# A change to a kernel

A Trainium2 kernel in raw Bass. Each change is traced through the code before it is run; then its result is given, and at the end why.

## The inputs

From the reference program:

~~~python
kernel_name = 'mk_gnn_ffn_d1_gnn_r32_635c2d'
~~~

The reference program's inputs, by name, type and shape:

~~~text
x: float32 [10000, 512]
src: int32 [5000]
dst: int32 [5000]
edge_type_2: int32 [5000]
L0_gnn_basis1: float32 [30, 512, 512]
L0_gnn_att1: float32 [2, 30]
L0_gnn_gate_w1: float32 [2, 512, 1]
L0_gnn_root1: float32 [512, 512]
L0_gnn_bias1: float32 [512]
L0_gnn_basis2: float32 [30, 512, 512]
L0_gnn_att2: float32 [2, 30]
L0_gnn_gate_w2: float32 [2, 512, 1]
L0_gnn_root2: float32 [512, 512]
L0_gnn_bias2: float32 [512]
L0_ffn_gate_w: float32 [8, 512]
L0_ffn_gate_b: float32 [8]
L0_ffn_sw1: float32 [2, 64, 512]
L0_ffn_sb1: float32 [2, 64]
L0_ffn_sw2: float32 [2, 512, 64]
L0_ffn_sb2: float32 [2, 512]
L0_ffn_rw1: float32 [8, 64, 512]
L0_ffn_rb1: float32 [8, 64]
L0_ffn_rw2: float32 [8, 512, 64]
L0_ffn_rb2: float32 [8, 512]
~~~

## The kernel

This version passes the check below. Parts that the changes do not touch are left out, as marked.

~~~python
from contextlib import ExitStack
import concourse.bass as bass
from concourse import mybir
F32 = mybir.dt.float32
F32R = mybir.dt.float32r
I32 = mybir.dt.int32
I16 = mybir.dt.int16
ALU = mybir.AluOpType
ACT = mybir.ActivationFunctionType
AX_X = mybir.AxisListType.X
P = 128
EPS = 1e-5
class Pos:
    def __init__(self, k, i=None, step=0):
        self.k, self.i, self.step = k, i, step
    def __add__(self, n):
        return Pos(self.k + n, self.i, self.step)
    def times(self, a, b=0):
        c = a * self.k + b
        return c if self.i is None else self.i * (a * self.step) + c
    def div(self, n):
        assert self.step % n == 0
        return Pos(self.k // n, self.i, self.step // n)
    def mod(self, n):
        assert self.step % n == 0
        return self.k % n
def wait(eng, sem, value):
    if not isinstance(value, int) or value > 0:
        eng.wait_ge(sem, value)
def gnn_moe_kernel(nc, x, src, dst, etype, basis, att, gate_w, root, bias,
                   moe_gate_wT, moe_gate_b, w1T, sb1, rb1, w2T, sb2, rb2, out):
    N, H = x.shape
    E = src.shape[0]
    KC = H // P
    QT = 4
    NB = basis[0].shape[0]
    R = att[0].shape[0]
    NE = rb1.shape[0]
    FH = w1T.shape[1]
    FC = FH // P
    NT = N // P + 1
    TAIL = N - P
    NG = NT // 2
    assert N % P and NT == 2 * NG + 1 and NT % 8 == 7
    PW = 2 * P
    NPAIR = (E + R * (PW - 1)) // PW
    ET = 2 * NPAIR
    assert NPAIR % 2 == 1
    ER, EC = 125, E // 125
    ISUB = 120 // NB
    BP = NB * ISUB
    BMAIN = BP // 16 * 16
    CS = P // 4
    EARLY = 28
    TURN_AT, REPEATS_AT, W_SPLIT_AT = 34, 42, [68, 64]
    LEADS = {19: -4, 15: -3, 11: -2, 0: -1}
    TRASH = N
    NQ = N // (4 * P) + 1
    QLAST = 3
    LATE, LATE2 = 5, 11
    NA, NC = NT - LATE, NT - LATE2
# ... lines 62 to 64 left out
    SA, SB, SL, SC, SD, SE = "A", "B", "late A", "C", "D", "late C"
    FORMED = [0, 2]
    y1 = nc.dram_tensor("y1", (N + PW, H), F32, kind="Internal").ap()
    z = nc.dram_tensor("z", (N + PW, H), F32, kind="Internal").ap()
    records = nc.dram_tensor("records", (P * ET + P * EC, 2), I32, kind="Internal").ap()
    src_rows = nc.dram_tensor("src_rows", (ET, P), I16, kind="Internal").ap()
    w_dram = [nc.dram_tensor(f"w_dram{l}", (R * ISUB, P, H), F32, kind="Internal").ap() for l in range(2)]
    ctx = ExitStack()
    with ctx:
        base = nc.sbuf_base + (-nc.sbuf_base) % 64
        top = [base]
        def place(name, shape, dt=F32, at=None):
            size = 2 if dt == I16 else 4
            for n in shape[1:]:
                size *= n
            if at is None:
                at = top[0]
                top[0] = at + size + (-size) % 32
            return nc.alloc_sbuf_tensor_at(name, shape, dt, offset=at), at + size + (-size) % 32
        def sb(name, shape, dt=F32):
            return place(name, shape, dt)[0]
# ... lines 86 to 88 left out
        before = sb("before", [P, P])
# ... lines 90 to 216 left out
        bank = [ctx.enter_context(nc.psum_tensor(f"bank{i}", [P, 512], F32)) for i in range(8)]
        tpb, outb, wb, cnt = bank[0:2], bank[2:4], bank[4:6], bank[6]
        downb = [*wb, *tpb]
        def sem(name):
            return ctx.enter_context(nc.semaphore(name))
# ... lines 222 to 279 left out
        s_qag = sem("group_mean_and_variance")
        s_qrs = sem("group_rstd")
        s_rt = sem("router_step")
        s_stw = sem("expert_weights_loaded")
# ... lines 284 to 288 left out
        s_xr = [sem(f"x_loaded{i}") for i in range(2)]
        s_zx = sem("z_plus_x")
        s_qst = sem("group_stats")
        s_qn = sem("group_normalised")
# ... lines 293 to 312 left out
        def wait_apart(eng, sem, value):
            wait(eng, sem, value)
            if not isinstance(value, int):
                eng.sem_inc(s_apart[0 if eng.engine == mybir.EngineType.DVE else 1], 1)
        def phase_of(S):
            for name, t0, t1 in ((SA, 0, NA), (SL, NA, NT), (SC, 0, NC), (SE, NC, NT)):
                if START[name] + t0 <= S < START[name] + t1:
                    return name, S - START[name]
            return None, 0
        START = {SA: A0, SB: B0, SL: L0 - NA, SC: C0, SD: D0, SE: E0 - NC}
        NODES_BEFORE = {SA: 0, SL: 0, SC: NT, SE: NT}
        PAIRS_BEFORE = {SB: 0, SD: NPAIR}
        LAYER = {SA: 0, SB: 0, SL: 0, SC: 1, SD: 1, SE: 1}
        LAST = {SA: NA - 1, SC: NC - 1}
        STORES = [[(n // 2 + 1 - i) // 2 for i in range(2)] for n in (NA, NC)]
        def stored(i, layer):
            return 16 * sum(STORES[l][i] for l in range(layer + 1))
        def buffer_free(i, gg):
            return gg.div(2).times(16, 16 * (STORES[0][i] - (NG + 1) // 2) if gg.k > NG else 0)
        class Step:
            def __init__(self, phase, t):
                self.phase, self.t = phase, t
                self.layer = LAYER[phase]
                self.T = t + START[phase]
                self.n = t + NODES_BEFORE[phase]
                self.g = t.div(2)
                self.gg = t.div(2) + (NG + 1) * self.layer
        class Pair:
            def __init__(self, phase, u):
                self.phase, self.u = phase, u
                self.layer = LAYER[phase]
                self.T = START[phase] + 2 * u
                self.U = PAIRS_BEFORE[phase] + u
                self.e = 2 * self.U
                self.two = 2 * (self.U % 2)
                self.own = 1 - u % 2
        def scattered(eng, layer):
            for j in range(2):
                eng.wait_ge(s_scat[j], 16 * NPAIR * (layer + 1))
        def pair_at(phase, u):
            return Pair(phase, u) if 0 <= u < NPAIR else None
        def later(st, ahead):
            if st.t.i is not None:
                return Step(st.phase, st.t + ahead)
            name, k = phase_of(st.T.k + ahead)
            return Step(name, Pos(k)) if name == st.phase else None
        def lead_in(st):
            left = LAST[st.phase] - st.t.k if st.phase in LAST else -1
            if st.t.i is None and left in LEADS:
                return (SB if st.phase == SA else SD), LEADS[left]
            return None
# ... lines 364 to 373 left out
        LATE_DMAS = (LATE + 1) // 2
        def chunk_end(layer):
            return 2 * (CS - FORMED[layer])
        def w_step(st):
            if st.phase not in LAST or st.t.mod(2) == 0 or (st.t.i is None and st.t.k >= chunk_end(st.layer)):
                return None
            return st.t.div(2) + (FORMED[st.layer] + CS * st.layer)
        def pair_rows(table, g, tiles):
            if tiles == 1:
                return table[TAIL:N, :].rearrange("(p j) d -> p j d", j=1)
            pairs = table[0:2 * P * NG, :].rearrange("(g p j) d -> g p j d", p=P, j=2)
            if g.i is None:
                return pairs[g.k]
            return pairs[bass.ds(g.times(1), 1)].rearrange("g p j d -> p (g j) d")
        late_steps = [Step(SL, Pos(t)) for t in range(NA, NT)]
        late2_steps = [Step(SE, Pos(t)) for t in range(NC, NT)]
        LATE2_PAIRS = range(NC // 2, NG)
        def late2_buffer(g):
            k = (g - NC // 2) % 4
            return (yout[:, k % 2, :, :], k) if k < 2 else ((xn_a, late_out)[k - 2][:, :, :], k)
        def late2_added(eng):
            for k in range(5):
                eng.wait_ge(s_late2[k], 16 * (len(LATE2_PAIRS[k::4]) if k < 4 else 1))
        def is_tail(st):
            return st.t.i is None and st.t.k == NT - 1
        def walk_groups(eng, group):
            for q in range(4):
                group(Pos(q))
            with eng.Fori(1, NQ // 4 - 1) as i:
                for k in range(4):
                    group(Pos(k, i, 4))
            for q in range(NQ - 4, NQ):
                group(Pos(q))
        def tiles_of(q):
            return QLAST if q.i is None and q.k == NQ - 1 else QT
        def missing(q):
            return q.i is None and q.k >= NQ
        block = ctx.enter_context(nc.Block())
        @block.sync
        def _(sp):
            def load_pair(phase, g):
                gg = g + (NG + 1) * LAYER[phase]
                tiles = 1 if g.i is None and g.k == NG else 2
                table = x if phase == SA else y1
                sp.dma_start(xin[:, gg.mod(4), 0:tiles, :], pair_rows(table, g, tiles)).then_inc(s_xin[gg.mod(4)], 16)
            def load_basis(layer, c):
                rows = basis[layer].rearrange("b (s i) o -> (b s) i o", s=ISUB)
                sl = slice(4 * c.k, 4 * c.k + 4) if c.i is None else bass.ds(c.times(4), 4)
                cg = c + CS * layer
                for q in (slice(0, BMAIN), slice(BMAIN, BP)):
                    sp.dma_start(basis_t[q, cg.mod(2), :, :], rows[q, sl, :]).then_inc(s_bin[cg.mod(2)], 16)
# ... lines 425 to 473 left out
            def store_pair(phase, g):
                gg = g + (NG + 1) * LAYER[phase]
                tiles = 1 if g.i is None and g.k == NG else 2
                n = g.times(2, tiles + NODES_BEFORE[phase])
                wait(sp, s_y, n)
                table = y1 if phase == SA else z
                assert tiles == 2
                sp.dma_start(pair_rows(table, g, tiles), yout[:, gg.mod(2), 0:tiles, :]).then_inc(s_ystore[gg.mod(2)], 16)
            def zero_late_rows(layer):
                for table, r in zero_rows[layer]:
                    n = min(P, N + PW - r)
                    sp.dma_start(table[r:r + n, :], zeros[0:n, :]).then_inc(s_zero_rows, 16)
            def flush_stores(phase):
                store_pair(phase, Pos(LAST[phase] // 2))
            def load_experts():
                sp.wait_ge(s_mm, D0)
                sp.dma_start(stage_w1[:], w1T.rearrange("(k p) f -> p k f", p=P)).then_inc(s_stw, 16)
                sp.dma_start(stage_w2[:], w2T.rearrange("(c p) d -> p c d", p=P)).then_inc(s_stw, 16)
# ... lines 492 to 523 left out
            def q_rows(table, q):
                if q.i is None and q.k == NQ - 1:
                    return table[N - QLAST * P:N, :].rearrange("(p j) d -> p j d", j=QLAST)
                groups = table[0:QT * P * (NQ - 1), :].rearrange("(q p j) d -> q p j d", p=P, j=QT)
                if q.i is None:
                    return groups[q.k]
                return groups[bass.ds(q.times(1), 1)].rearrange("q p j d -> p (q j) d")
            def q_tiles(q):
                return QLAST if q.i is None and q.k == NQ - 1 else QT
            def load_group(q):
                if q.i is None and q.k >= NQ:
                    return
                load_z(q)
                load_x(q)
            def load_z(q):
                n = q_tiles(q)
                wait(sp, s_ost[q.mod(4)], q.div(4).times(16))
                sp.dma_start(zr[:, q.mod(4), 0:n, :], q_rows(z, q)).then_inc(s_zin[q.mod(4)], 16)
            def load_x(q):
                n = q_tiles(q)
                wait(sp, s_zx, q.times(1, -1))
                sp.dma_start(xr[:, q.mod(2), 0:n, :], q_rows(x, q)).then_inc(s_xr[q.mod(2)], 16)
            def store_group(q):
                n = q_tiles(q)
                wait(sp, s_oe, q.times(QT, n))
                if n != QT:
                    sp.wait_ge(s_ost[(q.k - 1) % 4], 16 * ((q.k - 1) // 4 + 1))
                sp.dma_start(q_rows(out, q), zr[:, q.mod(4), 0:n, :]).then_inc(s_ost[q.mod(4)], 16)
# ... lines 552 to 563 left out
            def group(q):
                if q.i is not None or q.k > 0:
                    store_group(q + (-1))
                load_group(q + 3)
            walk_groups(sp, group)
            store_group(Pos(NQ - 1))
            for i in range(4):
                sp.wait_ge(s_ost[i], 16 * (NQ // 4))
        @block.gpsimd
        def _(pool):
            pool.memset(ident[:], 0.0).then_inc(s_pool, 1)
            pool.memset(ones[:], 1.0).then_inc(s_pool, 1)
            pool.memset(zeros[:], 0.0).then_inc(s_pool, 1)
            pool.memset(fill_rec[:], 0).then_inc(s_pool, 1)
            pool.iota(e_iota[:], [[1, EC]], base=0, channel_multiplier=EC,
                      allow_small_or_imprecise_dtypes=True).then_inc(s_pool, 1)
            pool.iota(t_iota[:], [[1, NPAIR + 1]], base=0, channel_multiplier=0,
                      allow_small_or_imprecise_dtypes=True).then_inc(s_pool, 1)
            pool.iota(trash_f[:].rearrange("p (u j) -> p u j", j=2), [[0, NPAIR], [P, 2]], base=TRASH, channel_multiplier=1,
                      allow_small_or_imprecise_dtypes=True).then_inc(s_pool, 1)
            pool.memset(lo_row[:], 1.0).then_inc(s_pool, 1)
            pool.memset(minus_half[:], -0.5)
            pool.memset(b2lo[:], 0.0).then_inc(s_pool, 1)
            pool.memset(b2[:], 0.0).then_inc(s_pool, 1)
            pool.wait_ge(s_pool, 10)
            pool.affine_select(out=ident[:], in_=ident[:], compare_op=ALU.not_equal, fill=1.0, base=0,
                               pattern=[[-1, P]], channel_multiplier=1).then_inc(s_pool, 1)
            pool.affine_select(out=lower[:], in_=ones[:], compare_op=ALU.is_gt, fill=0.0, base=0,
                               pattern=[[-1, P]], channel_multiplier=1).then_inc(s_pool, 1)
            pool.affine_select(out=before[:], in_=ones[:], compare_op=ALU.is_gt, fill=0.0, base=0,
                               pattern=[[1, P]], channel_multiplier=-1).then_inc(s_pool, 1)
            pool.iota(fill_rec[:, :, 0].rearrange("p (u j) -> p u j", j=2), [[0, NPAIR], [P, 2]], base=TRASH,
                      channel_multiplier=1).then_inc(s_pool, 1)
            pool.affine_select(out=lo_row[:], in_=lo_row[:], compare_op=ALU.is_ge, fill=0.0, base=-NR2,
                               pattern=[[0, 1]], channel_multiplier=1).then_inc(s_pool, 1)
            pool.wait_ge(s_pool, 15)
            pool.affine_select(out=lo_row[:], in_=lo_row[:], compare_op=ALU.is_ge, fill=0.0, base=2 * NR2 - 1,
                               pattern=[[0, 1]], channel_multiplier=-1).then_inc(s_pool, 1)
            picks = b2lo[:, :].rearrange("p (e f) -> p e f", f=64)
            pool.affine_select(out=picks, in_=picks, compare_op=ALU.not_equal, fill=1.0, base=0,
                               pattern=[[-1, NE], [0, 64]], channel_multiplier=1).then_inc(s_pool, 1)
            pool.wait_ge(s_pool, 17)
            pool.affine_select(out=picks, in_=picks, compare_op=ALU.not_equal, fill=1.0, base=-2 * NR2,
                               pattern=[[-1, NE], [0, 64]], channel_multiplier=1).then_inc(s_pool, 1)
            pool.wait_ge(s_pool, 18)
            pool.tensor_copy(sel[:], picks).then_inc(s_pool, 1)
            pool.memset(e_rec[:], 0).then_inc(s_pool, 1)
            pool.iota(e_pos[:], [[1, EC]], base=P * ET, channel_multiplier=EC).then_inc(s_pool, 1)
            pool.wait_ge(s_pool, 21)
            pool.sem_inc(s_const, 1)
            for l in range(2):
                for r in range(R):
                    pool.dma_start(att_c[:, l, r:r + 1],
                                   att[l][r].rearrange("(b a) -> b a", a=1).to_broadcast([NB, ISUB])
                                   .rearrange("b (s a) -> b s a", a=1)).then_inc(s_recl, 16)
            def rstd_of(r, m, mean, var, key, index, done):
                n = r.shape[-1]
                pool.tensor_scalar(r, var, EPS, None, ALU.add).then_inc(key, 1)
                wait(pool, key, index.times(2, 1))
                pool.tensor_tensor(r, r, minus_half[:, 0:n], ALU.pow).then_inc(key, 1)
                wait_apart(pool, key, index.times(2, 2))
                for i in range(n):
                    ins = pool.tensor_scalar(m[:, i:i + 1], mean[:, i:i + 1], r[:, i:i + 1], -1.0, ALU.mult, ALU.mult)
                ins.then_inc(done, 1)
            def pair_rstd(g):
                s, n = g.mod(4), 1 if g.i is None and g.k == NG else 2
                wait_apart(pool, s_ag, g.times(2, n))
                rstd_of(rstd[:, s, 0:n], nmr[:, s, 0:n], mv[:, s, 0:n, 0], mv[:, s, 0:n, 1], s_rs,
                        g, s_stat)
            for g in range(4):
                pair_rstd(Pos(g))
            pool.wait_ge(s_fill, 16)
            pool.wait_ge(s_pos, 1)
            for g in range(EC // 4):
                pair_rstd(Pos(4 + g))
                for c in range(4 * g, 4 * g + 4):
                    pool.indirect_dma_start(out=records, in_=e_rec[:, c, :], in_offset=None,
                                            out_offset=bass.IndirectOffsetOnAxis(ap=e_pos[:, c:c + 1], axis=0))\
                        .then_inc(s_rec, 16)
            pairs_done = 4 + EC // 4
            pair_rstd(Pos(pairs_done))
            pool.wait_ge(s_rec, 16 * EC)
            rec = fill_rec
            pool.dma_start(rec[:], records[0:P * ET, :].rearrange("(p t) c -> p t c", p=P)).then_inc(s_recl, 16)
            pair_rstd(Pos(pairs_done + 1))
            pool.wait_ge(s_recl, 16 * (2 * R + 1))
            pool.tensor_copy(src_slot[:], rec[:, :, 0]).then_inc(s_slots, 1)
            pool.tensor_copy(dst_slot[:], rec[:, :, 1]).then_inc(s_slots, 1)
            turn_g = TURN_AT // 2 + 3
            for g in range(pairs_done + 2, turn_g):
                pair_rstd(Pos(g))
            pool.wait_ge(s_row16, 1)
            pool.dma_start(src_rows, src_row16[:]).then_inc(s_srow, 16)
            pair_rstd(Pos(turn_g))
            pool.wait_ge(s_srow, 16)
            pool.wait_ge(s_rooth, 2)
            pool.wait_ge(s_rootl, 2)
            pool.dma_start(row_src[:],
                           src_rows.rearrange("(a t) p -> a (t p)", a=1).to_broadcast([P, ET * P])).then_inc(s_srcb, 16)
            def gather(pr):
                for e, t in ((pr.e, 2 * pr.u), (pr.e + 1, 2 * pr.u + 1)):
                    wait(pool, s_xn, e - 5)
                    pool.indirect_dma_start(out=gx[:, e % 6, :], out_offset=None, in_=x if pr.phase == SB else y1,
                                            in_offset=bass.IndirectOffsetOnAxis(ap=dst_slot[:, t:t + 1], axis=0))\
                        .then_inc(s_gx[e % 6], 16)
            def scatter(pr):
                if pr.u == 0:
                    if pr.phase == SB:
                        pool.wait_ge(s_sidx, 1)
                    pool.wait_ge(s_zero_rows, 16 * sum(len(zero_rows[l]) for l in range(pr.layer + 1)))
                    for i in range(2):
                        pool.wait_ge(s_ystore[i], stored(i, pr.layer))
                for j in range(2):
                    wait(pool, s_scat[j], 16 * pr.U)
                for e, t in ((pr.e, 2 * pr.u), (pr.e + 1, 2 * pr.u + 1)):
                    pool.wait_ge(s_msg, e + 1)
                    pool.indirect_dma_start(out=y1 if pr.phase == SB else z,
                                            out_offset=bass.IndirectOffsetOnAxis(ap=scat_slot[:, t:t + 1], axis=0),
                                            in_=msg[:, e % 4, :], in_offset=None, compute_op=ALU.add)\
                        .then_inc(s_scat[e % 2], 16)
            def edge_root(pr):
                r = erstd[:, pr.two:pr.two + 2, 0]
                pool.wait_ge(s_ers, pr.U + 1)
                pool.tensor_tensor(r, r, minus_half[:, 0:2], ALU.pow).then_inc(s_erp, 1)
            def ahead(phase, u):
                a4, a5 = pair_at(phase, u + 4), pair_at(phase, u + 5)
                if a5 and a5.u > 2:
                    gather(a5)
                if phase == SB and a4:
                    edge_root(a4)
            def edges(phase):
                for u in range(NPAIR):
                    if u:
                        scatter(Pair(phase, u - 1))
                    ahead(phase, u)
                scatter(Pair(phase, NPAIR - 1))
            first_g = turn_g + 1
            for left, u in LEADS.items():
                last_g = min(NG, (NA - 1 - left + 3) // 2) if left else NG
                for g in range(first_g, last_g + 1):
                    if u == -4 and g == last_g:
                        for v in range(3):
                            gather(Pair(SB, v))
                    pair_rstd(Pos(g))
                first_g = last_g + 1
                ahead(SB, u)
            edges(SB)
            scattered(pool, 0)
            for g in range(NA // 2, NG):
                pool.wait_ge(s_y, 2 * g + 2)
                pool.dma_start(pair_rows(y1, Pos(g), 2), yout[:, g % 2, :, :], accum_op=ALU.add).then_inc(s_late, 16)
            pool.wait_ge(s_y, NT)
            again = P - N % P
            pool.dma_start(y1[TAIL + again:N, :], xn_e[again:P, 0, :], accum_op=ALU.add).then_inc(s_late, 16)
            pool.wait_ge(s_late, 16 * LATE_DMAS)
            for u in range(3):
                gather(Pair(SD, u))
            for u in range(-4, 0):
                ahead(SD, u)
            edges(SD)
            scattered(pool, 1)
            def add_late2(g):
                rows, k = late2_buffer(g)
                pool.wait_ge(s_y, NT + 2 * g + 2)
                pool.dma_start(pair_rows(z, Pos(g), 2), rows, accum_op=ALU.add).then_inc(s_late2[k], 16)
            def group(q):
                if not missing(q + 3):
                    add_x(q + 3)
                if not missing(q + 2):
                    group_rstd(q + 2)
            def group_rstd(q):
                s, n = q.mod(2), tiles_of(q)
                wait_apart(pool, s_qag, q.times(QT, n))
                rstd_of(qrstd[:, s, 0:n], qnmr[:, s, 0:n], qmv[:, s, 0:n, 0], qmv[:, s, 0:n, 1], s_qrs,
                        q, s_qst)
            def add_x(q):
                n = tiles_of(q)
                wait(pool, s_zin[q.mod(4)], q.div(4).times(16, 16))
                wait(pool, s_xr[q.mod(2)], q.div(2).times(16, 16))
                zq = zr[:, q.mod(4), 0:n, :]
                pool.tensor_tensor(zq, zq, xr[:, q.mod(2), 0:n, :], ALU.add).then_inc(s_zx, 1)
            for g in LATE2_PAIRS[:4]:
                add_late2(g)
            group_rstd(Pos(0))
            add_x(Pos(1))
            for g in LATE2_PAIRS[4:]:
                add_late2(g)
            pool.wait_ge(s_y, 2 * NT)
            pool.dma_start(z[TAIL + again:N, :], scratch[again:P, :], accum_op=ALU.add).then_inc(s_late2[4], 16)
            group_rstd(Pos(1))
            pool.wait_ge(s_cw3, 1)
            add_x(Pos(2))
            walk_groups(pool, group)
        @block.scalar
        def _(act):
            act.wait_ge(s_root[0], 16)
            act.activation(root1h[:], stage0[:], ACT.Copy).then_inc(s_rooth, 1)
            def norm(st):
                par, j = st.gg.mod(4), st.t.mod(2)
                wait(act, s_stat, st.gg.times(1, 1))
                if st.phase == SL and st.t.k < NA + 2:
                    wait(act, s_tp, st.t.k - 1)
                else:
                    wait(act, s_tp, st.T.times(1, -1))
                act.activation(xn_a[:, st.t.mod(2), :], xin[:, par, j, :], ACT.Identity,
                               bias=nmr[:, par, j:j + 1], scale=rstd[:, par, j:j + 1]).then_inc(s_norm, 1)
            def hi(st):
                wait(act, s_tp, st.T.times(1, 1))
                wait(act, s_mm, st.T.times(1, -1))
                s = st.T.mod(2)
                f = ACT.Relu if st.layer else ACT.Copy
                act.activation(th_a[:, s, :], tpb[s][:], f).then_inc(s_hi, 1)
            def edge_hi(pr):
                for b in range(2):
                    wait(act, s_tp, pr.T + b + 1)
                    wait(act, s_mm, pr.T - 2)
                    act.activation(th[pr.own][:, b, :], tpb[(pr.T + b) % 2][:], ACT.Copy).then_inc(s_hi, 1)
            def edge_xn(pr):
                for e in (pr.e, pr.e + 1):
                    s = e % 4
                    wait(act, s_el, e - 3)
                    if pr.phase == SB:
                        wait(act, s_est, pr.U + 1)
                        act.activation(xn_e[:, s, :], gx[:, e % 6, :], ACT.Identity, bias=enmr[:, s, :],
                                       scale=erstd[:, s, :]).then_inc(s_xn, 1)
                    else:
                        wait(act, s_gx[e % 6], 16 * (e // 6 + 1))
                        if pr.u == 0:
                            act.wait_ge(s_late, 16 * LATE_DMAS)
                        act.activation(xn_e[:, s, :], gx[:, e % 6, :], ACT.Relu).then_inc(s_xn, 1)
            def edge_gated(pr):
                s = pr.two
                wait(act, s_gate, pr.e + 2)
                act.activation(gate[:, s:s + 2], logit[:, s:s + 2], ACT.Sigmoid).then_inc(s_sig, 1)
                wait(act, s_sig, pr.U + 1)
                if pr.u:
                    wait(act, s_tp, pr.T)
                for j in range(2):
                    act.activation(eh[:, j, :], xn_e[:, s + j, :], ACT.Copy, scale=gate[:, s + j:s + j + 1]).then_inc(s_eh, 1)
            def message(pr, j):
                e = pr.e + j
                wait(act, s_mm, pr.T + j + 1)
                wait(act, s_scat[j], 16 * (pr.U - 1))
                act.activation(msg[:, e % 4, :], outb[(pr.T + j) % 2][:], ACT.Copy).then_inc(s_msg, 1)
            def w_evac(c):
                u = c.div(2)
                wait(act, s_w, c.times(1, 1))
                if c.mod(2) == 0:
                    wait(act, s_wst[u.mod(2)], u.div(2).times(64))
                act.activation(wevac[:, u.mod(2), c.mod(2), :], wb[c.mod(2)][:], ACT.Copy).then_inc(s_wv, 1)
            def w_hi(layer, m):
                act.wait_ge(s_wl, 32 * (layer + 1))
                act.activation(wrh[:, m, :], wrl[:, m, :].bitcast(F32), ACT.Copy).then_inc(s_wh, 1)
            def expert_hi(n):
                act.wait_ge(s_stw, 32)
                o, i = (w1h, stage_w1) if n < FC else (w2h, stage_w2)
                m = slice(512 * (n % FC), 512 * (n % FC) + 512)
                o, i = (t[:].rearrange("p k f -> p (k f)")[:, m] for t in (o, i))
                act.activation(o, i, ACT.Copy).then_inc(s_ewh, 1)
            def pair_step(phase, u):
                a1, a2, a3 = (pair_at(phase, u + n) for n in (1, 2, 3))
                if u > 0:
                    message(Pair(phase, u - 1), 1)
                if a1:
                    edge_hi(a1)
                if a2:
                    edge_gated(a2)
                if a3:
                    edge_xn(a3)
                if u >= 0:
                    message(Pair(phase, u), 0)
                if phase == SD and u >= NPAIR - 5:
                    expert_hi(u - (NPAIR - 5))
            def step(st):
                a1, a2 = later(st, 1), later(st, 2)
                lead = lead_in(st)
                if a1:
                    hi(a1)
                if a2 and st.phase == SA:
                    norm(a2)
                elif st.phase == SA:
                    norm(Step(SL, st.t + 2))
                c = w_step(st)
                if c is not None:
                    w_evac(c)
                if st.t.i is None:
                    if st.phase == SA and st.t.k == 1:
                        act.wait_ge(s_root[1], 16)
                        act.activation(root2h[:], stage1[:], ACT.Copy).then_inc(s_rooth, 1)
                    if 0 <= st.t.k - W_SPLIT_AT[st.layer] < R * ISUB // 2:
                        for m in range(2):
                            w_hi(st.layer, 2 * (st.t.k - W_SPLIT_AT[st.layer]) + m)
                if lead:
                    pair_step(*lead)
            norm(Step(SA, Pos(0)))
            norm(Step(SA, Pos(1)))
            hi(Step(SA, Pos(0)))
            walk(act, SA, step)
            for u in range(NPAIR):
                pair_step(SB, u)
            hi(late_steps[0])
            message(Pair(SB, NPAIR - 1), 1)
            for st in late_steps:
                if not is_tail(st):
                    hi(Step(SL, st.t + 1))
                if st.t.k + 2 < NT:
                    norm(Step(SL, st.t + 2))
            for c in range(FORMED[1]):
                w_evac(Pos(CS + c))
            hi(Step(SC, Pos(0)))
            walk(act, SC, step)
            for u in range(NPAIR):
                pair_step(SD, u)
            hi(late2_steps[0])
            message(Pair(SD, NPAIR - 1), 1)
            def q_norm(q):
                n = tiles_of(q)
                wait(act, s_qst, q.times(1, 1))
                wait(act, s_qtp, q.times(KC))
                for j in range(n):
                    act.activation(tn[:, j, :], zr[:, q.mod(4), j, :], ACT.Identity,
                                   bias=qnmr[:, q.mod(2), j:j + 1],
                                   scale=qrstd[:, q.mod(2), j:j + 1]).then_inc(s_qn, 1)
            def q_hi(q, k):
                n = tiles_of(q)
                wait(act, s_qtp, q.times(KC, k + 1))
                if k == 0:
                    wait(act, s_dn, q.times(QT, -QT))
                act.activation(tth[:, q.mod(2), k, 0:n * P], tpb[k % 2][:, 0:n * P], ACT.Copy).then_inc(s_qth, 1)
            def gelu(q, c):
                n = tiles_of(q) * P
                u = 5 * q.k + c
                wait(act, s_up, q.times(FC, c + 1))
                wait(act, s_gl, q.times(FC, c - 1))
                act.activation(gel[:, u % 2, 0:n], outb[u % 2][:, 0:n], ACT.Gelu,
                               bias=b1[:, c:c + 1]).then_inc(s_ge, 1)
            def g_hi(q, c):
                n = tiles_of(q) * P
                if c == 0:
                    wait(act, s_ge, q.times(FC, 1))
                    wait(act, s_dn, q.times(QT))
                    source = gel[:, (5 * q.k) % 2, 0:n]
                else:
                    wait(act, s_gs, q.times(NE // 2, c))
                    source = gsc[:, (c - 1) % 2, 0:n]
                act.activation(gth[:, c, 0:n], source, ACT.Copy).then_inc(s_gh, 1)
            def q_exp(q):
                n = tiles_of(q)
                wait(act, s_l2, q.times(1, 1))
                act.activation(ex[:, 0:n, :], lg2[:, 0:n, :], ACT.Exp).then_inc(s_ex, 1)
            def q_logits(q):
                n = tiles_of(q) * P
                wait(act, s_lg, q.times(1, 1))
                act.activation(lgt[:, 0:n], bank[7][:, 0:n], ACT.Copy).then_inc(s_lgt, 1)
            def q_weights(q):
                n = tiles_of(q) * P
                wait(act, s_cwt, q.times(1, 1))
                act.activation(cwt[0:3 * NR2, q.mod(2), 0:n], bank[7][0:3 * NR2, 0:n], ACT.Copy).then_inc(s_ct, 1)
            def group(q):
                nxt = q + 1
                for c in range(FC):
                    begun = q.i is None and q.k == 0 and c < 2
                    if not begun:
                        gelu(q, c)
                    if c == 0 and not begun:
                        g_hi(q, c)
                    if c < KC and not missing(nxt):
                        q_hi(nxt, c)
                    if c:
                        g_hi(q, c)
# ... lines 934 to 958 left out
        def _(pe):
            def product(out_ap, hi_t, lo_t, hi_m, lo_m, ks, start=True, stop=True):
                ks = list(ks)
                for k in ks:
                    for a, b in ((hi_t, hi_m), (lo_t, hi_m), (hi_t, lo_m)):
                        first = start and k == ks[0] and a is hi_t and b is hi_m
                        last = stop and k == ks[-1] and b is lo_m
                        ins = pe.matmul(out_ap, a(k), b(k), start=first, stop=last)
                return ins
            pe.wait_ge(s_const, 1)
            pe.wait_ge(s_cnt, 1)
            pe.matmul(cnt[0:ER, 0:1], before[0:ER, 0:ER], e_scan[:, EC - 1:EC], start=True, stop=True)
            pe.matmul(cnt[:, 1:2], ones[0:ER, :], e_scan[:, EC - 1:EC], start=True, stop=True).then_inc(s_cnt, 1)
            def transpose(st):
                s = st.T.mod(2)
# ... lines 974 to 996 left out
            def multiply(st):
                s = st.T.mod(2)
                wait(pe, s_lo, st.T.times(1, 1))
                if st.phase == SL and st.t.k < NA + 2:
                    pe.wait_ge(s_msg, ET - 1 + st.t.k - NA)
                elif st.phase == SE and st.t.k < NC + 2:
                    pe.wait_ge(s_msg, 2 * ET - 1 + st.t.k - NC)
                else:
# ... lines 1005 to 1011 left out
                def w(t):
                    return lambda k: t[:, bass.ds(r * ISUB + k, 1), :].rearrange("p m o -> p (m o)")
# ... lines 1014 to 1018 left out
                    def turned(t):
                        return lambda k: t[pr.own][:, k // 2, (k % 2) * PW + j * P:(k % 2) * PW + (j + 1) * P]
                    product(outb[(pr.T + j) % 2][:], turned(th), turned(tl), w(wrh), w(wrl), range(KC)).then_inc(s_mm, 1)
            def w_rows(c, layer):
                wait(pe, s_bin[c.mod(2)], c.div(2).times(32, 32))
                wait(pe, s_wv, c.times(1, -1))
                for j in range(4):
                    ins = pe.matmul(wb[c.mod(2)][32 * j:32 * j + 32, :], att_block[layer][:], basis_t[:, c.mod(2), j, :],
                                    start=True, stop=True, tile_position=(0, 32 * j))
                ins.then_inc(s_w, 1)
            def step(st):
# ... lines 1030 to 1044 left out
            def pair_step(phase, u):
                a1 = pair_at(phase, u + 1)
                if a1:
                    edge_turn(a1)
                if u == 0:
                    pe.wait_ge(s_wlo, R * ISUB * (LAYER[phase] + 1))
                edge_multiply(Pair(phase, u))
# ... lines 1052 to 1094 left out
            def spread(q, c):
                n = tiles_of(q) * P
                if c == 1:
                    wait(pe, s_ct, q.times(1, 1))
                wait(pe, s_gs, q.times(NE // 2, c - 1))
                pe.matmul(cnt[:, 0:n], sel[:, 2 * c - 2:2 * c, :].rearrange("p e f -> p (e f)"), cwt[:, q.mod(2), 0:n],
                          start=True, stop=True).then_inc(s_bc, 1)
            def logits(q):
                wait(pe, s_qtl, q.times(KC, KC))
# ... lines 1104 to 1110 left out
            def logits_by_token(q):
                wait(pe, s_lgt, q.times(1, 1))
                for j in range(tiles_of(q)):
                    ins = pe.transpose(bank[7][:, j * P:(j + 1) * P], lgt[:, j * P:(j + 1) * P], ident[:])
                ins.then_inc(s_lgx, 1)
            def transpose_weights(q):
                wait(pe, s_cw3, q.times(1, 1))
                for j in range(tiles_of(q)):
                    ins = pe.transpose(bank[7][0:3 * NR2, j * P:(j + 1) * P],
                                       cw3[:, j, :, :].rearrange("p a b -> p (a b)"), ident[:])
                ins.then_inc(s_cwt, 1)
            def down(q, j):
                wait(pe, s_oe, q.times(QT, j - 3))
                o = downb[j][:]
                pe.matmul(o, cwt[:, q.mod(2), j * P:(j + 1) * P], b2r[:], start=True, stop=False)
                for c in range(FC):
                    if j == 0:
# ... lines 1128 to 1158 left out
        def _(dve):
            chained = [0]
            def link(ins):
                chained[0] += 1
                ins.then_inc(s_chain, 1)
                dve.wait_ge(s_chain, chained[0])
# ... lines 1165 to 1217 left out
            def edge_turned_lo(pr):
                for b in range(2):
                    wait(dve, s_hi, pr.T + b + 1)
                    dve.tensor_tensor(tl[pr.own][:, b, :], tpb[(pr.T + b) % 2][:], th[pr.own][:, b, :].bitcast(F32),
                                      ALU.subtract).then_inc(s_lo, 1)
            def y_out(st):
                wait(dve, s_mm, st.T.times(1, 1))
                apart = is_tail(st)
                if st.phase == SE and st.g.k - 4 in LATE2_PAIRS and not apart:
                    dve.wait_ge(s_late2[0], 16)
                elif st.t.mod(2) == 0 and not apart and (st.phase != SE or late2_buffer(st.g.k)[1] < 2):
                    wait(dve, s_ystore[st.gg.mod(2)], buffer_free(st.gg.mod(2), st.gg))
                if st.t.i is None and st.t.k == 0 and st.phase == SA:
# ... lines 1231 to 1233 left out
                if apart:
                    target = scratch[:] if st.layer else xn_e[:, 0, :]
                elif st.phase == SE:
                    target = late2_buffer(st.g.k)[0][:, st.t.mod(2), :]
                else:
# ... lines 1239 to 1252 left out
            def edge_shift(pr):
                s = slice(pr.two, pr.two + 2)
                dve.wait_ge(s_erp, pr.U + 1)
                dve.scalar_tensor_tensor(out=enmr[:, s, 0], in0=emv[:, s, 0], scalar=-1.0, in1=erstd[:, s, 0],
                                         op0=ALU.mult, op1=ALU.mult).then_inc(s_est, 1)
# ... lines 1258 to 1266 left out
            def edge_lo(pr):
                for j in range(2):
                    s = pr.two + j
                    dve.wait_ge(s_eh, pr.e + j + 1)
                    dve.scalar_tensor_tensor(out=el[:, j, :], in0=xn_e[:, s, :], scalar=gate[:, s:s + 1],
                                             in1=eh[:, j, :].bitcast(F32), op0=ALU.mult, op1=ALU.subtract).then_inc(s_el, 1)
            def edge_same(pr):
                if pr.U > 1:
                    dve.wait_ge(s_tp, pr.T - 2 if pr.u > 1 else (pr.u + 1) * 2 + B0 + ET - 4)
                rows = row_src[:, pr.u * PW:(pr.u + 1) * PW]
                for j in range(2):
                    t = 2 * pr.u + j
                    dve.tensor_scalar(same[:, pr.U % 2, j, :], rows, src_slot[:, t:t + 1], None,
                                      ALU.is_equal).then_inc(s_same, 1)
            def w_lo(layer, m):
                dve.wait_ge(s_wh, R * ISUB * layer + m + 1)
                dve.tensor_tensor(wrl[:, m, :], wrl[:, m, :].bitcast(F32), wrh[:, m, :].bitcast(F32),
                                  ALU.subtract).then_inc(s_wlo, 1)
            def expert_lo(n):
                dve.wait_ge(s_ewh, n + 1)
                o, i, h = (w1l, stage_w1, w1h) if n < FC else (w2l, stage_w2, w2h)
                m = slice(512 * (n % FC), 512 * (n % FC) + 512)
                o, i, h = (t[:].rearrange("p k f -> p (k f)")[:, m] for t in (o, i, h))
                dve.tensor_tensor(o, i, h.bitcast(F32), ALU.subtract).then_inc(s_ewl, 1)
            def find_repeats(first, count):
                for t in range(first, first + count):
                    first_row, masked = (t // 2 * PW, ones_lower[:, 0:PW]) if t % 2 else (t * P, lower[:])
                    n = masked.shape[-1]
                    wait(dve, s_dup, t)
                    dve.scalar_tensor_tensor(out=msg[:, 3, 0:n], in0=row_src[:, first_row:first_row + n],
                                             scalar=src_slot[:, t:t + 1], in1=masked, op0=ALU.is_equal, op1=ALU.mult,
                                             accum_out=dups[:, t:t + 1]).then_inc(s_dup, 1)
            def scatter_rows():
                dve.wait_ge(s_dup, ET)
                link(dve.tensor_scalar(keep[:], dups[:], 0.5, None, ALU.is_lt))
                link(dve.tensor_tensor(dups[:], src_slot[:], trash_f[:], ALU.subtract))
                link(dve.tensor_tensor(dups[:], dups[:], keep[:], ALU.mult))
                dve.tensor_tensor(scat_slot[:], dups[:], trash_f[:], ALU.add).then_inc(s_sidx, 1)
# ... lines 1305 to 1323 left out
            def step(st):
# ... lines 1325 to 1327 left out
                    lo(a1)
                if b1_:
                    y_out(b1_)
                if a4 and st.phase == SA:
                    pair_stats(a4)
                elif st.phase == SA:
                    pair_stats(Step(SL, st.t + 4))
                    if st.t.k + 1 == NA:
                        pair_stats(late_steps[-1])
                if st.t.i is None:
                    if st.phase == SA and st.t.k == 1:
                        dve.wait_ge(s_rooth, 2)
                        dve.tensor_tensor(root2l[:], stage1[:], root2h[:].bitcast(F32), ALU.subtract).then_inc(s_rootl, 1)
                    if st.phase == SA and st.t.k == TURN_AT + 1:
                        dve.wait_ge(s_turned, 1)
                        dve.tensor_copy(src_row16[:], bank[7][0:ET, 0:P]).then_inc(s_row16, 1)
                    if st.phase == SA and st.t.k == REPEATS_AT:
                        dve.wait_ge(s_srcb, 16)
                    if st.phase == SA and REPEATS_AT <= st.t.k < REPEATS_AT + ET // 3:
                        find_repeats(3 * (st.t.k - REPEATS_AT), 3)
                    if st.phase == SA and st.t.k == REPEATS_AT + ET // 3:
                        scatter_rows()
                    if 0 <= st.t.k - W_SPLIT_AT[st.layer] < R * ISUB // 2:
                        for m in range(2):
                            w_lo(st.layer, 2 * (st.t.k - W_SPLIT_AT[st.layer]) + m)
                if lead:
                    pair_step(*lead)
            for t in range(2):
                pair_stats(Step(SA, Pos(t)))
            dve.wait_ge(s_rooth, 1)
            dve.tensor_tensor(root1l[:], stage0[:], root1h[:].bitcast(F32), ALU.subtract).then_inc(s_rootl, 1)
            for t in range(2, 4):
                pair_stats(Step(SA, Pos(t)))
            lo(Step(SA, Pos(0)))
            walk(dve, SA, step)
            for u in range(NPAIR):
                pair_step(SB, u)
            lo(late_steps[0])
            for st in late_steps:
                if not is_tail(st):
                    lo(Step(SL, st.t + 1))
                y_out(st)
            lo(Step(SC, Pos(0)))
            walk(dve, SC, step)
            for u in range(NPAIR):
                pair_step(SD, u)
            def bias_rows():
                dve.wait_ge(s_sm2, 16 * (2 + FC + 6))
                link(dve.tensor_copy(b2r[:], b2[:]))
                link(dve.tensor_tensor(b2lo[:], b2[:], b2r[:].bitcast(F32), ALU.subtract))
                link(dve.tensor_tensor(b2lo[:], b2lo[:], b2r[:].bitcast(F32), ALU.subtract))
                link(dve.scalar_tensor_tensor(out=b2r[:], in0=b2lo[:], scalar=lo_row[:, 0:1], in1=b2r[:].bitcast(F32),
                                              op0=ALU.mult, op1=ALU.add))
            def router_tiles():
                scattered(dve, 1)
                dve.memset(topv[:], -1.0)
                for k in range(KC):
                    dve.tensor_copy(gwp[:, k, :], zeros[:, 0:P])
                for i in range(2):
                    ins = dve.tensor_copy(cwt[:, i, :], zeros[:])
                link(ins)
                link(dve.tensor_copy(gwp[:, :, 0:NE], gw[:]))
                dve.tensor_tensor(gwp[:, :, NE:2 * NE], gw[:], gwp[:, :, 0:NE].bitcast(F32), ALU.subtract)
                dve.memset(cw3[:, :, 0:2, :], 1.0)
                dve.memset(cw3[:, :, 2, :], 0.0).then_inc(s_qs, 1)
                dve.wait_ge(s_qs, 1)
            def q_stats(q, js, done):
                s = q.mod(2)
                for j in js:
                    if j == 0:
                        wait(dve, s_zx, q.times(1, 1))
                    dve.bn_stats(qbn[:, s, j, :], zr[:, q.mod(4), j, :]).then_inc(s_qbn, 1)
                if done:
                    n = tiles_of(q)
                    wait_apart(dve, s_qbn, q.times(QT, n))
                    for j in range(n):
                        dve.bn_aggr(qmv[:, s, j, :], qbn[:, s, j, :]).then_inc(s_qag, 1)
            def q_lo(q, k):
                n, s = tiles_of(q) * P, q.mod(2)
                wait(dve, s_qth, q.times(KC, k + 1))
                dve.tensor_tensor(ttl[:, s, k, 0:n], tpb[k % 2][:, 0:n], tth[:, s, k, 0:n].bitcast(F32),
                                  ALU.subtract).then_inc(s_qtl, 1)
            def weigh(q, c):
                n = tiles_of(q) * P
                wait(dve, s_ge, q.times(FC, c + 1))
                wait(dve, s_bc, q.times(NE // 2, c))
                dve.tensor_tensor(gsc[:, (c - 1) % 2, 0:n], gel[:, (5 * q.k + c) % 2, 0:n], cnt[:, 0:n],
                                  ALU.mult).then_inc(s_gs, 1)
            def g_lo(q, c):
                n = tiles_of(q) * P
                wait(dve, s_gh, q.times(FC, c + 1))
                source = gel[:, (5 * q.k) % 2, 0:n] if c == 0 else gsc[:, (c - 1) % 2, 0:n]
                dve.tensor_tensor(gtl[:, c, 0:n], source, gth[:, c, 0:n].bitcast(F32), ALU.subtract).then_inc(s_gl, 1)
            def steps(q, total):
                done = [0]
                def chain(ins, last=False):
                    done[0] += 1
                    ins.then_inc(s_rt, 1)
                    wait_apart(dve, s_rt, q.times(total, done[0]))
                return chain, done
            ROUTER = 14
            def route_a(q, chain):
                n = tiles_of(q)
                wait(dve, s_lgx, q.times(1, 1))
                parts = bank[7][:, 0:n * P].rearrange("p (j k e) -> p j e k", k=P // NE, e=NE)[:, :, :, 0:2]
                chain(dve.tensor_reduce(lgs[:, 0:n, :], parts, AX_X, ALU.add))
                chain(dve.tensor_tensor(lg[:, 0:n, :], lgs[:, 0:n, :],
                                        gbias[:].rearrange("p (a e) -> p a e", a=1).to_broadcast([P, n, NE]), ALU.add))
                chain(dve.tensor_reduce(mx[:, 0:n], lg[:, 0:n, :], AX_X, ALU.max))
                wait(dve, s_ex, q.times(1))
                dve.tensor_tensor(lg2[:, 0:n, :], lg[:, 0:n, :],
                                  mx[:, 0:n].rearrange("p (j a) -> p j a", a=1).to_broadcast([P, n, NE]),
                                  ALU.subtract).then_inc(s_l2, 1)
            def route_b(q, chain):
                n = tiles_of(q)
                wait(dve, s_ex, q.times(1, 1))
                chain(dve.tensor_reduce(sm[:, 0:n], ex[:, 0:n, :], AX_X, ALU.add))
                chain(dve.reciprocal(rc[:, 0:n], sm[:, 0:n]))
                chain(dve.tensor_tensor(pr[:, 0:n, :], ex[:, 0:n, :],
                                        rc[:, 0:n].rearrange("p (j a) -> p j a", a=1).to_broadcast([P, n, NE]), ALU.mult))
                for j in range(n):
                    ins = dve.max(mx8[:, j, :], pr[:, j, :])
                chain(ins)
                chain(dve.tensor_copy(topv[:, 0:n, 0:2], mx8[:, 0:n, 0:2]))
                for j in range(n):
                    ins = dve.match_replace(rest[:, j, :], topv[:, j, :], pr[:, j, :], 0.0)
                chain(ins)
                chain(dve.tensor_tensor(cw[:, 0:n, :], pr[:, 0:n, :], rest[:, 0:n, :], ALU.subtract))
                chain(dve.tensor_copy(cwh[:, 0:n, :], cw[:, 0:n, :]))
                wait(dve, s_cwt, q.times(1))
                chain(dve.tensor_copy(cw3[:, 0:n, 0, 0:NE], cwh[:, 0:n, :].bitcast(F32)))
                chain(dve.tensor_copy(cw3[:, 0:n, 1, 0:NE], cwh[:, 0:n, :].bitcast(F32)))
                chain(dve.tensor_tensor(cw3[:, 0:n, 2, 0:NE], cw[:, 0:n, :], cwh[:, 0:n, :].bitcast(F32), ALU.subtract))
                dve.sem_inc(s_cw3, 1)
            def q_out(q, j):
                wait(dve, s_dn, q.times(QT, j + 1))
                zt = zr[:, q.mod(4), j, :]
                dve.tensor_tensor(zt, downb[j][:], zt, ALU.add).then_inc(s_oe, 1)
            def group(q):
                nxt, nn = q + 1, q + 2
                for c in range(FC):
                    if c:
                        weigh(q, c)
                    else:
                        g_lo(q, c)
                    if c < KC and not missing(nxt):
                        q_lo(nxt, c)
                    if c:
                        g_lo(q, c)
                    if not missing(nn) and c < tiles_of(nn):
                        q_stats(nn, [c], c == tiles_of(nn) - 1)
                chain, _ = steps(nxt, ROUTER)
                if not missing(nxt):
                    route_a(nxt, chain)
                q_out(q, 0)
                if not missing(nxt):
                    route_b(nxt, chain)
                for j in range(1, tiles_of(q)):
                    q_out(q, j)
            def add_first():
                dve.wait_ge(s_xr[0], 16)
                dve.wait_ge(s_zin[0], 16)
                for j in range(QT):
                    ins = dve.tensor_tensor(zr[:, 0, j, :], zr[:, 0, j, :], xr[:, 0, j, :], ALU.add)
                ins.then_inc(s_zx, 1)
            lo(late2_steps[0])
            for i, st in enumerate(late2_steps):
                if not is_tail(st):
                    lo(Step(SE, st.t + 1))
                y_out(st)
                if i < FC:
                    expert_lo(FC + i)
                elif i == FC:
                    bias_rows()
                elif i == FC + 1:
                    router_tiles()
                elif i == FC + 2:
                    add_first()
                elif i == FC + 3:
                    q_stats(Pos(0), range(QT), True)
            for k in range(KC):
                q_lo(Pos(0), k)
            chain, _ = steps(Pos(0), ROUTER)
            route_a(Pos(0), chain)
            q_stats(Pos(1), range(QT), True)
            route_b(Pos(0), chain)
            late2_added(dve)
            walk_groups(dve, group)
def kernel(**inputs):
    import numpy as _np
    import concourse.bacc as _bacc
    from concourse import mybir as _mybir
    from concourse.bass_utils import run_bass_kernel_spmd as _run
    nc = _bacc.Bacc("TRN2", target_bir_lowering=False, num_devices=1)
    f = {k.replace("L0_", ""): _np.asarray(v) for k, v in inputs.items()}
    laid = {k: f[k] for k in ("x", "src", "dst", "edge_type_2", "gnn_basis1", "gnn_basis2", "gnn_att1", "gnn_att2",
                              "gnn_gate_w1", "gnn_gate_w2", "gnn_root1", "gnn_root2", "gnn_bias1", "gnn_bias2",
                              "ffn_gate_b", "ffn_sb1", "ffn_rb1", "ffn_sb2", "ffn_rb2")}
    d = f["x"].shape[1]
    laid["gate_wT"] = f["ffn_gate_w"].T
    laid["w1T"] = _np.concatenate([f["ffn_sw1"].reshape(-1, d), f["ffn_rw1"].reshape(-1, d)]).T
    laid["w2T"] = _np.concatenate([f["ffn_sw2"].transpose(0, 2, 1).reshape(-1, d),
                                   f["ffn_rw2"].transpose(0, 2, 1).reshape(-1, d)])
    arrays, ap = {}, {}
    for name, a in laid.items():
        a = _np.ascontiguousarray(a)
        arrays["in_" + name] = a
        ap[name] = nc.dram_tensor("in_" + name, a.shape, _mybir.dt.from_np(a.dtype), kind="ExternalInput").ap()
    out = nc.dram_tensor("out", f["x"].shape, _mybir.dt.from_np(f["x"].dtype), kind="ExternalOutput").ap()
    gnn_moe_kernel(nc, ap["x"], ap["src"], ap["dst"], ap["edge_type_2"], [ap["gnn_basis1"], ap["gnn_basis2"]],
                   [ap["gnn_att1"], ap["gnn_att2"]], [ap["gnn_gate_w1"], ap["gnn_gate_w2"]],
                   [ap["gnn_root1"], ap["gnn_root2"]], [ap["gnn_bias1"], ap["gnn_bias2"]],
                   ap["gate_wT"], ap["ffn_gate_b"], ap["w1T"], ap["ffn_sb1"], ap["ffn_rb1"], ap["w2T"],
                   ap["ffn_sb2"], ap["ffn_rb2"], out)
    r = _run(nc, [arrays], core_ids=[0])
    return r.results[0]["out"]
~~~

## The check

Each version is built for the chip and then run in the instruction-level simulator with its race detector on. The run must end, and the outputs must be finite and agree with the reference within bounds. A version can fail by a data race, a semaphore race, a deadlock, NaN or inf, wrong values, a read of memory that it has not written, or a refusal by the build. The simulator fills memory that was never written with NaN and refuses most reads of bytes that still belong to an earlier tile.

## Change 1, to the kernel above

~~~diff
--- before.py
+++ after.py
@@ -742,15 +742,17 @@
                 wait(pool, s_xr[q.mod(2)], q.div(2).times(16, 16))
                 zq = zr[:, q.mod(4), 0:n, :]
                 pool.tensor_tensor(zq, zq, xr[:, q.mod(2), 0:n, :], ALU.add).then_inc(s_zx, 1)
-            for g in LATE2_PAIRS[:4]:
+            for g in LATE2_PAIRS[:3]:
                 add_late2(g)
-            group_rstd(Pos(0))
+            pool.wait_ge(s_zx, 1)
             add_x(Pos(1))
-            for g in LATE2_PAIRS[4:]:
+            for g in LATE2_PAIRS[3:]:
                 add_late2(g)
+                if g == LATE2_PAIRS[3]:
+                    group_rstd(Pos(0))
+            group_rstd(Pos(1))
             pool.wait_ge(s_y, 2 * NT)
             pool.dma_start(z[TAIL + again:N, :], scratch[again:P, :], accum_op=ALU.add).then_inc(s_late2[4], 16)
-            group_rstd(Pos(1))
             pool.wait_ge(s_cw3, 1)
             add_x(Pos(2))
             walk_groups(pool, group)
~~~

### Trace

1. The diff, hunk by hunk, all on the Pool queue.
- The first accumulate loop shrinks from `LATE2_PAIRS[:4]` to `[:3]`. This touches `z`, the late buffers and `s_late2`.
- `group_rstd(Pos(0))` before `add_x(Pos(1))` becomes `pool.wait_ge(s_zx, 1)`. This touches `zr[:,1]`, `xr[:,1]` and `s_zx`.
- The second loop becomes `[3:]`, with `group_rstd(Pos(0))` after its first entry. This touches `qmv`, `qrstd` and `qnmr` slot 0, `s_qrs` and `s_qst`.
- `group_rstd(Pos(1))` moves ahead of the tail accumulate (`scratch`, `s_late2[4]`).

2. Counts. `NC = NT - 11` is even and `NG = (NT-1)/2`, so `LATE2_PAIRS` has five entries, k = 0,1,2,3,0, and eleven late steps i = 0..10. The slices `[:3]` and `[3:]` cover all five once, in the old order. `add_late2` waits for `NT + 2 * g + 2`, so the pairs need `y_out` of i = 1, 3, 5, 7 and 9. With FC = 5, Vector runs `bias_rows` at i=5, `router_tiles` at i=6, `add_first` at i=7 and `q_stats(Pos(0))` at i=8.

3. Does `add_x(Pos(1))` before pair 3 block Vector? The new wait needs `s_zx` = 1 from `add_first` at i=7. Before that, Vector needs `y_out` up to i=7 and `scattered(dve, 1)`; Pool passed its own `scattered(pool, 1)` earlier. `y_out` at i=0..7 does not name `s_late2`, since only g-4 = NC/2 (i=8,9) waits for `s_late2[0]` 16. Pair 0 has been issued by then. `add_first` itself needs loads 0 only. No cycle appears here.

4. Does `add_x(Pos(1))` have its data? It waits `s_zin[1]` 16 and `s_xr[1]` 16. Those loads wait `s_ost` 0 and `s_zx` 0, so neither waits for Pool in the printed functions. The surrounding sync lines 552 to 563 are left out. The full count of 16 means the data landed, as the Trainium skill's DMA page states, so the bytes of both slots are in place.

5. Could the `s_zx` increments swap? `add_first` makes 1, and Pool's increment follows `pool.wait_ge(s_zx, 1)`, so it can only make 2. Without `group_rstd(Pos(0))` ahead, Pool may post 2 while Vector is at `wait(dve, s_zx, 1)` in `q_stats(Pos(0))`. That wait is after Vector's own increment, and the value 2 cannot exist without it. `load_x(3)` waits for 2 and overwrites `xr[:,1]` after its reader has completed. `load_x(2)` waits for 1, posted after the four adds reading `xr[:,0]`. The explicit wait closes this.

6. `group_rstd(Pos(0))` waits for `s_qag` 4, from i=8. Vector reaches i=8 through `s_late2[0]`, already issued. It now follows pair 3, which needs only i=7. Key values stay 1,2 then 3,4 on `s_qrs`, and `s_qst` goes 1,2, so Scalar's `q_norm` reads slot 0 at 1. Could Scalar need `q_norm(0)` before some late step? Its prerequisite is still i=8, as before, since pair 3 and `add_x(1)` both finish their waits by i=7.

7. Pair 4 then waits i=9; nothing in i=8 or i=9 waits for more than pair 0. Its reuse of buffer 0 is guarded by the `s_late2[0]` wait, and its increment 16→32 comes after that wait was passed, so that wait is met by pair 0 alone.

8. `group_rstd(Pos(1))` ahead of the tail waits for `s_qag` 8. Vector's order is late steps, `q_lo(Pos(0))`, `route_a`, `q_stats(Pos(1))`, `route_b`, `late2_added(dve)`. `q_lo` needs Scalar's `q_norm(0)`, fed by step 6; `q_stats(Pos(1))` needs `s_zx` 2, given. None of these printed waits names `s_late2[4]`, and `late2_added(dve)` comes after `s_qag` 8. The tail is then issued and Vector is released.

9. Could another engine wait for the tail earlier? `late2_added(eng)` takes an engine, and the sync, Scalar and PE lines that open the last phase are left out. A call ahead of `q_norm(0)` would close a cycle through step 8; no printed line shows one, and no verdict rests on it.

10. Slot reuse: `add_x(Pos(2))` still follows both `group_rstd` calls and `s_cw3`. `q_stats(Pos(2))` waits `s_zx` 3, so `qmv` slot 0 is read before it is rewritten. `scratch` is written at i=10 and read after `s_y` reaches `2 * NT`. Late rows of `z` are read only by the last groups, after Vector passed `late2_added(dve)` and posted `s_oe`; the later tail is still ahead of that.

11. Operands and engines are unchanged. The riskiest new order is `add_x(Pos(1))` ahead of `group_rstd(Pos(0))`, closed by `pool.wait_ge(s_zx, 1)`. Next comes the late tail, closed by `q_stats(Pos(1))` standing ahead of `late2_added(dve)`. The forecast is a pass, with the unseen callers of `late2_added` as the remaining doubt.

Verdict before the run: it passes the check (chance of passing: 80 in 100).

### Result

The version passed the check. It also gave the right result on a Trainium2 chip.

## Why change 1 passed

A near version failed with a data race:

~~~text
RaceCondition: Single-core race (core 0)
READ(xr_134) without proper synchronization with prior op WRITE(xr_134) that updates x_loaded0 to 32, but this READ only waited on x_loaded0 >= 16. The prior op is SDMA packets on HWDGE queue of SP (qSPDynamicHW) engines 0,1,2,3,4,5,6,7,8,9,10,11,12,13,14,15 (#463 on engine 0).
Prior Instruction I-1043 :  SP DMACopy wait:S[z_plus_x]>=1 out=[dt.float32@xr_134_set:[[4096, 128], [1, 2048]]] in=[dt.float32@in_x_set+524288:[[2048, 128], [1, 2048]]] queue=qSPDynamicHW mode=Copy oob_is_err=True cce_op=AluOpType.bypass single_packet=False ant_dge_precooked=True  update:S[x_loaded0]+=16
[cut]
~~~

From that version to this one:

~~~diff
--- before.py
+++ after.py
@@ -745,4 +745,5 @@
             for g in LATE2_PAIRS[:3]:
                 add_late2(g)
+            pool.wait_ge(s_zx, 1)
             add_x(Pos(1))
             for g in LATE2_PAIRS[3:]:
@@ -1507,10 +1508,9 @@
                 elif i == FC + 3:
                     q_stats(Pos(0), range(QT), True)
-                elif i == FC + 4:
-                    q_stats(Pos(1), range(QT), True)
             for k in range(KC):
                 q_lo(Pos(0), k)
             chain, _ = steps(Pos(0), ROUTER)
             route_a(Pos(0), chain)
+            q_stats(Pos(1), range(QT), True)
             route_b(Pos(0), chain)
             late2_added(dve)
~~~

The place most easily broken is the counter `s_zx`. Both Vector's `add_first` and Pool's `add_x(Pos(1))` raise it by 1, and `load_x` reads the bare count: group 2 waits for `s_zx` 1, then refills `xr[:, 0]`. That 1 must mean that `add_first` has finished reading group 0 there.

Before the change, `group_rstd(Pos(0))` stood ahead of `add_x(Pos(1))`. It waits for `s_qag` 4, which comes from `q_stats(Pos(0))`, after `add_first`. The change moves it later, and `pool.wait_ge(s_zx, 1)` takes over the ordering: only `add_first` can make 1, and Pool can only make 2.

The near version lacks that wait. It also runs `q_stats(Pos(1))` earlier, at `i == FC + 4`, but that call comes after `add_first` and does not touch `xr`. Pool's add needs only `s_zin[1]` and `s_xr[1]`, so it can post the first increment. The message shows the consequence: the prior write is an SP copy with `wait:S[z_plus_x]>=1` that raises `x_loaded0` to 32, while the read waited only for 16. Its source offset 524288 is that of group 2. The part of the message shown does not print the reader, but the code fixes it: among the printed readers of `xr[:, 0]` only `add_first` waits for 16, with `dve.wait_ge(s_xr[0], 16)`; `add_x(Pos(2))` waits for 32. The deciding rule, that a count of 1 which either of two producers can make first names neither, comes from the code.

The moved Pool work makes no cycle in the printed lines: `add_first` needs only buffer-0 loads, and `q_stats(Pos(1))` stands ahead of `late2_added(dve)`.

The trace in hindsight. The forecast was right. Step 5 decided it: `load_x(2)` waits for 1, and the new wait keeps that 1 for the end of the four adds reading `xr[:,0]`. The recounts hold: five pairs, eleven late steps, `s_y` met at i = 1, 3, 5, 7 and 9, and `s_qag` 4 and 8. FC = 5 is inferred from `5 * q.k + c`, not printed as a value. Steps 4, 8 and 9 lean on left-out sync, Scalar and PE lines; the simulator pass closes the doubt about a deadlock there for that run, and the chip run gave the right result as well.

To carry over. When reordering an engine's work moves one of two increments of a shared semaphore ahead of a step that ordered it behind the other, check that each wait on the bare count still implies the producer whose buffer it frees.
